# A change to a kernel

A Trainium2 kernel in raw Bass. Each change is traced through the code before it is run; then its result is given, and at the end why.

## The inputs

The reference program's inputs, by name, type and shape:

~~~text
x: float32 [2, 256, 128]
ctx_1024: float32 [2, 512, 128]
mask_BxS2_bk0: bool [2, 512]
L0_attn_Wq: float32 [128, 128]
L0_attn_Wk: float32 [128, 128]
L0_attn_Wv: float32 [128, 128]
L0_attn_Wp: float32 [128, 128]
L0_attn_bp: float32 [128]
L0_attn_conv_w: float32 [128, 3]
L0_attn_conv_b: float32 [128]
L0_xattn_Wq_c: float32 [128, 128]
L0_xattn_bq_c: float32 [128]
L0_xattn_Wk_s: float32 [128, 128]
L0_xattn_bk_s: float32 [128]
L0_xattn_Wv_s: float32 [128, 128]
L0_xattn_bv_s: float32 [128]
L0_xattn_Wq_s: float32 [128, 128]
L0_xattn_bq_s: float32 [128]
L0_xattn_Wk_c: float32 [128, 128]
L0_xattn_bk_c: float32 [128]
L0_xattn_Wv_c: float32 [128, 128]
L0_xattn_bv_c: float32 [128]
L0_xattn_Wg: float32 [128, 256]
L0_xattn_bg: float32 [128]
L0_ffn_gate_w: float32 [64, 128]
L0_ffn_gate_bias: float32 [64]
L0_ffn_eg_w: float32 [64, 64, 128]
L0_ffn_eu_w: float32 [64, 64, 128]
L0_ffn_ed_w: float32 [64, 128, 64]
L0_ffn_sg_w: float32 [128, 128]
L0_ffn_su_w: float32 [128, 128]
L0_ffn_sd_w: float32 [128, 128]
L1_attn_w_q: float32 [128, 16, 64]
L1_attn_w_k: float32 [128, 16, 64]
L1_attn_w_v: float32 [128, 16, 64]
L1_attn_w_o: float32 [128, 16, 64]
L1_xattn_Wq: float32 [128, 128]
L1_xattn_bq: float32 [128]
L1_xattn_Wk: float32 [128, 128]
L1_xattn_bk: float32 [128]
L1_xattn_Wv: float32 [128, 128]
L1_xattn_bv: float32 [128]
L1_xattn_Wo: float32 [128, 128]
L1_xattn_bo: float32 [128]
L1_ffn_router_w: float32 [8, 128]
L1_ffn_w_fc: float32 [8, 128, 512]
L1_ffn_b_fc: float32 [8, 512]
L1_ffn_w_proj: float32 [8, 512, 128]
L1_ffn_b_proj: float32 [8, 128]
~~~

## The kernel

This version passes the check below. Parts that the changes do not touch are left out, as marked.

~~~python
from contextlib import ExitStack
import numpy as np
import concourse.bass as bass
from concourse import mybir
F32 = mybir.dt.float32
F32R = mybir.dt.float32r
U8 = mybir.dt.uint8
ALU = mybir.AluOpType
ACT = mybir.ActivationFunctionType
AX = mybir.AxisListType.X
D = 128
NB = 2
S = 256
SC = 512
T = NB * S
C = NB * SC
TT = T // 128
HD = 8
NH = 16
E0, I0 = 64, 64
G0, TG0, K0 = 8, 4, 6
NP = E0 // 2
KQ = 64
HP = NH // 2
E1, H1, K1 = 8, 512, 2
HC = H1 // 128
NEG = -1.0e30
IDENT = [("ident", D)]
FRONT = [("xT", T), ("WkvT", 2 * D), ("WqT", D)]
LOCAL = [("conv", 4), ("blocks", D), ("heads", NH), ("x_tok", T), ("WpT", D)]
CROSS = [("ctxT", C), ("KsT_w", D), ("QsT_w", D), ("Vs_w", D), ("QcT_w", D), ("KcT_w", D), ("Vc_w", D),
         ("gate_w", 2 * D), ("cols", 5)]
ROUTE = [("gw", E0), ("reset8", TT * G0), ("reset64", TT * E0), ("rw", E1)]
HEADS = [("wo", NH * KQ), ("causal", 128), ("half", 2)]
MASKED = [("Kr_w", 4 * D), ("Qr_w", 4 * D), ("V_w", D), ("O_w", D), ("qb", 4), ("kb", 4), ("sel", 5)]
PACKS = {"ident": IDENT, "front": FRONT, "local": LOCAL, "cross": CROSS, "route": ROUTE, "heads": HEADS, "masked": MASKED}
ROWS = [("bp", D), ("bvs", D), ("bvc", D), ("gbias", E0), ("bv", D), ("bo", D)]
SEL_LO_Q, SEL_LO_K, SEL_MASK, SEL_MAX, SEL_MAXES = range(5)
REPS = 3
HROWS = 32
ROW_MAX, ROW_MASK = REPS * HD, REPS * HD + 1
# ... lines 42 to 48 stand in the diff
        hidden = ExitStack()
        late = ExitStack()
        late4 = ExitStack()
        late5 = ExitStack()
        late6 = ExitStack()
        def sb(name, shape, dt=F32, stack=ctx):
            return stack.enter_context(nc.sbuf_tensor(name, shape, dt))
        def sem(name):
            return ctx.enter_context(nc.semaphore(name))
        psum = ctx.enter_context(nc.psum_tensor("psum", [128, 8, 512], F32))
        pk = {n: sb("pk_" + n, [128, width(p)]) for n, p in PACKS.items() if n not in ("front", "local", "cross")}
        rowb = sb("rowb", [128, width(ROWS)])
        bpj = sb("bpj", [E1, D])
        maskb = sb("maskb", [128, C], U8)
        x_tok = sb("x_tok", [128, TT, D])
        res = sb("res", [128, TT, D])
        stats = sb("stats", [128, TT, 6])
        mv = sb("mv", [128, TT, 2])
        vare = sb("vare", [128, TT])
        rstd = sb("rstd", [128, TT])
        mhalf = sb("minus_half", [128, TT])
        one1 = sb("one", [128, 1])
        unused = sb("table_load_output", [128, 1])
        xT = sb("xT_f32", [128, T])
        xh = sb("xh", [128, T], F32R)
        xl = sb("xl", [128, T], F32R)
        identr = sb("identr", [128, 128], F32R)
        causr = sb("causr", [128, 128], F32R)
        KX = sb("k4_packed", [128, 4, C], F32R)
        Vf = sb("v4_packed", [128, C // 128 * NH * VW + HROWS - VW])
        Vx = Vf[:, 0:C // 128 * NH * VW].rearrange("p (c h w) -> p c h w", c=C // 128, h=NH)
        raw = sb("pair_raw", [128, 4, 512])
        whi = sb("pair_hi", [128, 4, 512], F32R)
        wlo = sb("pair_lo", [128, 4, 384], F32R)
        gwh = sb("gwh", [128, E0], F32R)
        gwl = sb("gwl", [128, E0], F32R)
# ... lines 85 to 87 left out
        sg = sb("silu_gate", [128, 2, T])
        h1 = sb("h_unweighted", [128, 2, T])
        score = sb("score", [128, TT, E0])
# ... lines 91 to 93 left out
        gt = sb("above", [128, TT * E0])
        eq = sb("equal", [128, TT * E0])
        cum = sb("equal_so_far", [128, TT * E0])
        selg = sb("selected", [128, TT * E0])
        wsum = sb("weight_sum", [128, TT])
        comb = sb("comb", [128, TT, E0])
# ... lines 100 to 115 left out
        ident = at["ident"]
        s_in = {n: sem("in_" + n) for n in [*PACKS, "rows", "bproj", "mask"]}
# ... lines 118 to 148 left out
        def norm_vector(dve, n, zz=Y):
# ... lines 150 to 161 left out
            for i in (0, 2):
                dve.tensor_scalar(x_tok[:, i, :], zz[:, i, :], mv[:, i, 0:1], rstd[:, i:i + 1],
                                  ALU.subtract, ALU.mult).then_inc(s_xn, 1)
# ... lines 165 to 169 left out
        def norm_tensor(pe, n):
            for i in range(TT):
                pe.wait_ge(s_xa if i % 2 else s_xn, n * 2 + i // 2 + 1)
                ins = pe.transpose(psum[:, (6, XB[n])[i // 2], i * 128:i * 128 + 128], x_tok[:, i, :], ident)
                if i % 2:
                    ins.then_inc(s_xT, 1)
        def norm_tiles(act, n):
            act.wait_ge(s_nm, n + 1)
            act.wait_ge(s_rstd, n + 1)
            for i in (1, 3):
                act.activation(x_tok[:, i, :], x_tok[:, i, :], ACT.Copy, scale=rstd[:, i:i + 1]).then_inc(s_xa, 1)
        def norm_scalar(act, n):
            norm_tiles(act, n)
            for h in range(2):
                act.wait_ge(s_xT, 2 * n + h + 1)
                c = slice(h * 256, h * 256 + 256)
                act.activation(xT[:, c] if n == 0 else xh[:, c], psum[:, (6, XB[n])[h], c], ACT.Copy).then_inc(s_xh, 1)
# ... lines 187 to 194 left out
        def residual_first(pe, r):
            pe.matmul(psum[:, 7, :], ident, r.rearrange("p t d -> p (t d)"), start=True, stop=False,
# ... lines 197 to 247 left out
        def stage0_tensor(pe):
# ... lines 249 to 272 left out
            for i in range(TT):
                ins = pe.transpose(psum[:, 0, i * 128:i * 128 + 128], att[:, i, :], ident)
# ... lines 275 to 296 left out
        def mask_rows(dve):
# ... lines 298 to 300 left out
            dstep(dve, dve.tensor_scalar(km[:], maskb[:], -NEG, NEG, ALU.mult, ALU.add))
            dve.tensor_scalar(kones[:], km[:], sel[:, SEL_MASK:SEL_MASK + 1], sel[:, SEL_MAXES:SEL_MAXES + 1],
                              ALU.mult, ALU.add).then_inc(s_mk, 1)
        def stage0_vector(dve):
# ... lines 305 to 315 left out
            dstep(dve, dve.tensor_scalar(loc[:], xs, cw[:, 1:2], cw[:, 3:4], ALU.mult, ALU.add))
            dstep(dve, dve.scalar_tensor_tensor(loc[:, :, 1:S], xs[:, :, 0:S - 1], cw[:, 0:1], loc[:, :, 1:S],
                                                ALU.mult, ALU.add))
            dstep(dve, dve.scalar_tensor_tensor(loc[:, :, 0:S - 1], xs[:, :, 1:S], cw[:, 2:3],
                                                loc[:, :, 0:S - 1], ALU.mult, ALU.add))
            dve.wait_ge(s_st, 1)
            dve.tensor_tensor(kvm[:, :, 0:D], state[:, :, 0:D],
                              at["blocks"].rearrange("p (o d) -> p o d", o=1).broadcast_to([128, NB, D]), ALU.mult)
            for b in range(NB):
                ins = dve.tensor_scalar(kvm[:, b, D:D + NH], at["heads"], state[:, b, D:D + 1], None, ALU.mult)
# ... lines 326 to 330 left out
            dve.tensor_tensor(att[:].rearrange("p t (h d) -> p t h d", h=NH),
                              num[:, :, 0:D].rearrange("p t (h d) -> p t h d", h=NH),
                              rden[:].rearrange("p t (h o) -> p t h o", o=1).broadcast_to([128, TT, NH, HD]),
                              ALU.mult).then_inc(s_att, 1)
# ... lines 335 to 338 left out
            dve.wait_ge(s_in["rows"], 16)
            dve.tensor_tensor(Vs[:], psum[:, 4:6, :].rearrange("p a (t d) -> p (a t) d", t=4),
                              at["bvs"].rearrange("p (o d) -> p o d", o=1).broadcast_to([128, 8, D]),
                              ALU.add).then_inc(s_cvd, 1)
        def stage0_scalar(act):
# ... lines 344 to 346 left out
            act.activation(v_one[:, :, 0:D], tiles(psum[:, 2, :]), ACT.Copy).then_inc(s_v, 1)
# ... lines 348 to 357 left out
        def stage0_pool(pool):
# ... lines 359 to 361 left out
            pool.wait_ge(s_in["ident"], 16)
            pool.tensor_tensor(identr[:], ident, one1[:].broadcast_to([128, 128]), ALU.mult).then_inc(s_ir, 1)
            pool.wait_ge(s_in["local"], 16)
            pool.wait_ge(s_in["rows"], 16)
            pool.tensor_tensor(res[:], tiles(at["x_tok"]),
                               at["bp"].rearrange("p (o d) -> p o d", o=1).broadcast_to([128, TT, D]),
# ... lines 368 to 403 left out
        def k4_pool(pool, n, part):
            if part == 0:
                pool.wait_ge(s_k4a, n + 1)
                pstep(pool, pool.tensor_tensor(
                    kxr[:, n % 4, :].bitcast(F32), kxr[:, n % 4, :].bitcast(F32),
                    at["sel"][:, SEL_LO_K:SEL_LO_K + 1].broadcast_to([128, 512]), ALU.mult))
# ... lines 410 to 418 left out
        def v4_scalar(act):
            for a in range(2):
                act.wait_ge(s_v4, a + 1)
                act.activation(vf[:, 4 * a:4 * a + 4, :, :],
                               psum[:, (4, 6)[a], :].rearrange("p (t h d) -> p t h d", t=4, h=NH),
                               ACT.Copy).then_inc(s_v4a, 1)
        def v4_pool(pool):
            pool.wait_ge(s_v4a, 2)
            pool.tensor_tensor(Vx[:, :, :, 0:HD], vf,
                               at["bv"].rearrange("p (o h d) -> p o h d", o=1, h=NH).broadcast_to([128, 8, NH, HD]),
# ... lines 429 to 471 left out
        def stage1_tensor(pe):
# ... lines 473 to 494 left out
            for i in range(TT):
                pe.wait_ge(s_n1, i + 1)
                for j in range(4):
                    bk = 3 + 2 * (i // 2) + j // 2
                    o_ = j % 2 * S + i % 2 * 128
                    ins = pe.transpose(psum[:, bk, o_:o_ + 128], P1[:, i, j * 128:j * 128 + 128], ident)
# ... lines 501 to 503 left out
            for k in range(8):
                pe.wait_ge(s_n2, k + 1)
                for j in range(2):
                    ins = pe.transpose(psum[:, BK2[k // 4 * 2 + j], k % 4 * 128:k % 4 * 128 + 128],
                                       P2[:, k, j * 128:j * 128 + 128], ident)
# ... lines 509 to 530 left out
            for i in range(TT):
                ins = pe.matmul(Y[:, i, :], gth[:, i * 128:i * 128 + 128], ident, start=False, stop=True,
# ... lines 533 to 538 left out
        def stage1_scalar(act):
# ... lines 540 to 551 left out
            for b in range(NB):
                act.wait_ge(s_t1, b + 1)
                act.activation(P1T[:, b, :, :].rearrange("p (a j) s -> p a (j s)", a=2),
                               psum[:, 3 + 2 * b:5 + 2 * b, :], ACT.Copy).then_inc(s_t1c, 1)
            stage2_early_scalar(act)
            act.wait_ge(s_o1, 1)
            act.activation(c2s[:], psum[:, 3, :], ACT.Copy).then_inc(s_o1c, 1)
            act.wait_ge(s_o2, 1)
            act.activation(s2c[:], psum[:, 4, :], ACT.Copy).then_inc(s_o2c, 1)
# ... lines 561 to 566 left out
        def stage1_vector(dve):
            dve.tensor_scalar(hbg[:], at["cols"][:, 4:5], 0.5, None, ALU.mult).then_inc(s_hbg, 1)
            for i in range(TT):
                dve.wait_ge(s_s1, i + 1)
                dstep(dve, dve.tensor_reduce(mx1[:, i:i + 1], psum[:, 3 + i, :], AX, ALU.max))
                dve.tensor_scalar(mx1[:, i:i + 1], mx1[:, i:i + 1], -SCALE1, None, ALU.mult).then_inc(s_m1, 1)
            dve.wait_ge(s_p1, 3)
            dve.tensor_tensor(Vc[:], tiles(psum[:, 2, :]),
                              at["bvc"].rearrange("p (o d) -> p o d", o=1).broadcast_to([128, TT, D]),
                              ALU.add).then_inc(s_p1v, 1)
            for k in range(4):
                dve.wait_ge(s_s2, k + 1)
                m = mx2[:, 2 * k:2 * k + 2]
                dstep(dve, dve.tensor_reduce(m, psum[:, BK2[k], :].rearrange("p (a s) -> p a s", a=2), AX, ALU.max))
                dve.tensor_scalar(m, m, -SCALE1, None, ALU.mult).then_inc(s_m2, 1)
            dve.wait_ge(s_e1, TT)
            dstep(dve, dve.reciprocal(sm1[:], sm1[:]))
            for i in range(TT):
                dve.tensor_scalar(P1[:, i, :], P1[:, i, :], sm1[:, i:i + 1], None, ALU.mult).then_inc(s_n1, 1)
            dve.wait_ge(s_e2, 8)
            dstep(dve, dve.reciprocal(sm2[:], sm2[:]))
            for k in range(8):
                dve.tensor_scalar(P2[:, k, :], P2[:, k, :], sm2[:, k:k + 1], 0.5, ALU.mult,
                                  ALU.mult).then_inc(s_n2, 1)
            for b in range(NB):
                dve.wait_ge(s_t2, b + 1)
                for j in range(2):
                    ins = dve.tensor_reduce(P2T[:, b, j, :], psum[:, BK2[2 * b + j], :].rearrange("p (s o) -> p s o", o=2),
                                            AX, ALU.add)
                ins.then_inc(s_t2c, 1)
            dve.wait_ge(s_o2c, 1)
            dve.wait_ge(s_o1c, 1)
            dstep(dve, dve.tensor_tensor(dif, c2s[:], s2c[:], ALU.subtract))
            dve.wait_ge(s_gt, 1)
            dstep(dve, dve.scalar_tensor_tensor(gth[:], gth[:], 1.0, dif, ALU.add, ALU.mult))
            dve.scalar_tensor_tensor(gth[:], gth[:], 0.5, s2c[:], ALU.mult, ALU.add).then_inc(s_mix, 1)
            norm_vector(dve, 1)
            norm_lo(dve, 1)
        def stage1_pool(pool):
            constants_pool(pool)
            for p in range(-1, 3):
                pair_lo(pool, p, p % 4)
            norm_pool(pool, 1)
# ... lines 610 to 615 stand in the diff
        Qrh = sb("q4_w_hi", [128, 4 * D], F32R, stack=late4)
        Qrl = sb("q4_w_lo", [128, 4 * D], F32R, stack=late4)
        xq = [sg[:, 0, :], sg[:, 1, :], h1[:, 0, :], h1[:, 1, :]]
        mxt = sb("max4", [128, 2, 2, 128], stack=late4)
        s_gu = [sem(f"pair_loaded_{i}") for i in range(4)]
        s_hhi = sem("pair_h_hi")
        s_hlo = sem("pair_h_lo")
        s_const = sem("rounded_constants")
        s_whi = sem("pair_hi_made")
        s_wlo = sem("pair_lo_made")
        s_lg = sem("logits")
        s_th = sem("logits_tanh")
        s_pg = sem("pair_gate")
        s_pu = sem("pair_up")
        s_pc = sem("pair_weights_spread")
        s_silu = sem("pair_silu")
        s_h1 = sem("pair_h_unweighted")
        s_h = sem("pair_h")
        s_d = sem("pair_down")
        s_c2 = sem("combine_weights")
        s_mT = sem("experts_sum_T_copied")
# ... lines 637 to 643 stand in the diff
            f = selg[:, 0:TT * n].rearrange("p (t e) -> p t e", t=TT)
            g_, e_, c_ = (a[:, 0:TT * n].rearrange("p (t e) -> p t e", t=TT) for a in (gt, eq, cum))
            for i in range(TT):
                ins = dve.max(m8[:, i, :], v[:, i, :])
            dstep(dve, ins)
            if pair:
                pair(dve)
            thr = m8[:, :, k - 1:k].broadcast_to([128, TT, n])
            dve.tensor_tensor(g_, v, thr, ALU.is_gt)
            dstep(dve, dve.tensor_tensor(e_, v, thr, ALU.is_equal))
            dve.tensor_tensor_scan(cum[:, 0:TT * n], reset, eq[:, 0:TT * n], 0.0, ALU.mult, ALU.add)
            dstep(dve, dve.tensor_reduce(cnt[:], g_, AX, ALU.add))
            dstep(dve, dve.tensor_scalar(cnt[:], cnt[:], -1.0, float(k), ALU.mult, ALU.add))
            dstep(dve, dve.tensor_tensor(c_, c_, bc(cnt[:], n), ALU.is_le))
            dstep(dve, dve.tensor_tensor(e_, e_, c_, ALU.mult))
            dstep(dve, dve.tensor_tensor(f, e_, g_, ALU.add))
            return f
        def normalised(dve, v, chosen, n, eps, done):
            c_ = comb[:].rearrange("p t e -> p (t e)")[:, 0:TT * n].rearrange("p (t e) -> p t e", t=TT)
            dstep(dve, dve.tensor_tensor(c_, v, chosen, ALU.mult))
            dstep(dve, dve.tensor_reduce(wsum[:], c_, AX, ALU.add))
            if eps:
                dstep(dve, dve.tensor_scalar(wsum[:], wsum[:], eps, None, ALU.add))
            dstep(dve, dve.reciprocal(wsum[:], wsum[:]))
# ... lines 668 to 682 stand in the diff
            pool.tensor_tensor(gwl[:], at["gw"], gwh[:].bitcast(F32), ALU.subtract)
            pstep(pool, pool.tensor_copy(rwh[:], at["rw"]))
            pool.tensor_tensor(rwl[:], at["rw"], rwh[:].bitcast(F32), ALU.subtract)
            pool.wait_ge(s_in["heads"], 16)
            pool.tensor_copy(causr[:], at["causal"]).then_inc(s_const, 1)
        def pair_lo(pool, p, slot):
            pool.wait_ge(s_whi, p + 2)
            pool.tensor_tensor(wlo[:, slot, :], raw[:, slot, 0:384], whi[:, slot, 0:384].bitcast(F32),
                               ALU.subtract).then_inc(s_wlo, 1)
        def stage2_pool(pool):
            for n in range(2, 4):
                k4_pool(pool, n, 0)
                k4_pool(pool, n, 1)
            for p in range(3, 11):
# ... lines 697 to 706 stand in the diff
        def pair_h_hi(act, p, par):
            if isinstance(p, int) and p < 0:
                act.wait_ge(s_h1, 1)
            else:
                act.wait_ge(s_h, p + 1)
# ... lines 712 to 717 stand in the diff
            act.wait_ge(s_h1, p)
# ... lines 719 to 725 stand in the diff
                           scale=0.5).then_inc(s_th, 1)
            act.wait_ge(s_pg, 1)
            act.activation(sg[:, 1, :], psum[:, 1, :], ACT.Silu).then_inc(s_silu, 1)
            pair_h_hi(act, -1, 1)
            pair_silu(act, 0, 0)
            v4_scalar(act)
            for n in range(4, 8):
# ... lines 733 to 745 stand in the diff
                    act.wait_ge(s_d, p + 1)
                    pair_hi(act, (p + 3) % 4, (p + 4) // 4)
                if p + 2 < NP:
                    pair_silu(act, p + 2, p % 2)
            act.wait_ge(s_d, NP + 1)
            act.activation(moeT[:], psum[:, 6, :], ACT.Copy).then_inc(s_mT, 1)
            norm_scalar(act, 2)
        def pair_h1(dve, p, par):
            dve.wait_ge(s_silu, p + 2)
            dve.wait_ge(s_pu, p + 2)
            dve.tensor_tensor(h1[:, par, :], psum[:, 2 + par, :], sg[:, par, :], ALU.mult).then_inc(s_h1, 1)
        def pair_h(dve, p, par):
# ... lines 758 to 763 stand in the diff
            dve.tensor_tensor(psum[:, 5, :], psum[:, 3, :], sg[:, 1, :], ALU.mult).then_inc(s_h1, 1)
        def pair_h_lo(dve, p, par):
            dve.wait_ge(s_hhi, p + 2)
            dve.tensor_tensor(hlo[:, par, :], psum[:, 4 + par, :], hhi[:, par, :].bitcast(F32),
                              ALU.subtract).then_inc(s_hlo, 1)
        def stage2_vector(dve):
            dve.wait_ge(s_th, 1)
            dve.wait_ge(s_in["route"], 16)
            dstep(dve, dve.tensor_scalar(score[:], score[:], 0.5, 0.5, ALU.mult, ALU.add))
            dstep(dve, dve.tensor_tensor(score[:], score[:],
                                         at["gbias"].rearrange("p (o e) -> p o e", o=1).broadcast_to([128, TT, E0]),
                                         ALU.add))
            by_group = score[:].rearrange("p t (g e) -> p (t g) e", g=G0)
            dstep(dve, dve.tensor_reduce(gsc[:].rearrange("p t g -> p (t g)"), by_group, AX, ALU.max))
            top_k(dve, gsc[:], G0, TG0, at["reset8"], pair_h_shared)
            dstep(dve, dve.tensor_tensor(by_group, by_group, bc(selg[:, 0:TT * G0], E0 // G0), ALU.mult))
            pair_h1(dve, 0, 0)
            chosen = top_k(dve, score[:], E0, K0, at["reset64"], lambda dve: pair_h_lo(dve, -1, 1))
            normalised(dve, score[:], chosen, E0, 1e-8, s_c2)
            dve.wait_ge(s_c2, 1)
            dstep(dve, dve.tensor_copy(combhl[:, :, 0:E0].bitcast(F32R), comb[:]))
# ... lines 785 to 801 stand in the diff
            pe.wait_ge(s_wlo, p + 2)
            if not isinstance(p, int) or p > 0:
                pe.wait_ge(s_h1, p)
            three(pe, psum[:, par, :], whi[:, slot, 0:128], wlo[:, slot, 0:128], xh[:], xl[:]).then_inc(s_pg, 1)
            three(pe, psum[:, 2 + par, :], whi[:, slot, 128:256], wlo[:, slot, 128:256], xh[:], xl[:]).then_inc(s_pu, 1)
        def pair_spread(pe, p, slot, par):
            pe.matmul(psum[:, 4 + par, :], whi[:, slot, 384:512], combT[:], start=True, stop=True).then_inc(s_pc, 1)
        def pair_down(pe, p, slot, par, first=False, last=False):
            pe.wait_ge(s_hlo, p + 2)
            three(pe, psum[:, 6, :], whi[:, slot, 256:384], wlo[:, slot, 256:384], hhi[:, par, :], hlo[:, par, :],
                  start=first, stop=last, skip=True).then_inc(s_d, 1)
        def stage2_tensor(pe):
            pe.wait_ge(s_xh, 4)
            pe.wait_ge(s_const, 1)
            for i in range(TT):
                t, o_ = slice(i * 128, i * 128 + 128), psum[:, 5, i * E0:i * E0 + E0]
                pe.matmul(o_, xh[:, t], gwh[:], start=True, stop=False)
                pe.matmul(o_, xh[:, t], gwl[:], start=False, stop=False)
                pe.wait_ge(s_xl, 1)
                ins = pe.matmul(o_, xl[:, t], gwh[:], start=False, stop=True)
            ins.then_inc(s_lg, 1)
            pair_gate_up(pe, -1, 3, 1)
            pair_gate_up(pe, 0, 0, 0)
            v4_tensor(pe)
            pe.wait_ge(s_v4a, 1)
            k4_tensor(pe, 4, 4)
            pe.wait_ge(s_v4a, 2)
            k4_tensor(pe, 5, 6)
            k4_tensor(pe, 6, 4)
            k4_tensor(pe, 7, 6)
            residual_first(pe, x_tok[:])
# ... lines 833 to 856 stand in the diff
            for i in range(TT):
                ins = pe.matmul(Y[:, i, :], moeT[:, i * 128:i * 128 + 128], ident, start=False, stop=True,
                                skip_group_check=True)
            ins.then_inc(s_y, 1)
            hold_clock(pe, 4, 13)
            norm_tensor(pe, 2)
            hold_clock(pe, 4, 2)
        UN = 2 * HP
        wsr = sb("head_w_raw", [128, HP, 384], stack=late)
        wsh = sb("head_w_hi", [128, HP, 384], F32R, stack=late)
        wsl = sb("head_w_lo", [128, HP, 384], F32R, stack=late)
        QS = sb("q_heads_scaled", [128, HP, T], stack=late)
        KS = sb("k_heads", [128, HP, T], stack=late)
        VS = sb("v_heads", [128, TT, HP, 128], stack=late)
        PP = sb("probs", [128, 3, 2, 384], stack=late)
        PT = sb("probs_T", [128, 2, 2, 384], stack=late)
        nmx = sb("minus_max", [128, 2, 4], stack=late)
        sums = sb("prob_sums", [128, 2, 4], stack=late)
        rsum = sb("prob_sums_inverse", [128, 2, 4], stack=late)
        OTs = sb("attended_T", [128, 2, S], stack=late)
        SCALE3 = 1.0 / float(np.sqrt(KQ))
        s_wsr = [sem(f"head_w_loaded_{i}") for i in range(HP)]
        s_ws = sem("head_w_split")
        s_jp = sem("heads_projected")
        s_ja = sem("heads_copied_act")
        s_jd = sem("heads_copied_dve")
        s_S = sem("head_scores")
        s_mx = sem("head_minus_max")
        s_ex = sem("head_exp")
        s_rs = sem("head_sums_inverted")
        s_nr = sem("head_probs_normed")
# ... lines 888 to 895 left out
        PROJ = FIRST + [("v", TT + i) for i in range(TT)]
        PBANK = [j % 6 for j in range(len(FIRST))] + [4, 5, 6, 4]
        by_act = [kind == "q" or (kind == "v" and n in (0, 2)) for kind, n in PROJ]
        def copied(j):
            return (s_ja, sum(by_act[:j + 1])) if by_act[j] else (s_jd, j + 1 - sum(by_act[:j + 1]))
        def stage3_sync(sp):
# ... lines 902 to 905 left out
            for p in range(HP):
                sp.dma_start(wsr[:, p, :], heads_w[p, :, :]).then_inc(s_wsr[p], 16)
# ... lines 908 to 911 left out
        def head_norm(pool, u):
            w = u % 3
            pool.wait_ge(s_rs, u + 1)
            pool.tensor_tensor(PP[:, w, :, 0:256], PP[:, w, :, 0:256], bc(rsum[:, u % 2, 0:2], 256), ALU.mult)
            pool.tensor_tensor(PP[:, w, :, 256:384], PP[:, w, :, 256:384], bc(rsum[:, u % 2, 2:4], 128),
                               ALU.mult).then_inc(s_nr, 1)
# ... lines 918 to 932 left out
        def head_project(pe, j):
            kind, n = PROJ[j]
# ... lines 935 to 939 left out
            if kind == "v":
# ... lines 941 to 948 left out
            else:
                w = slice(0, 128) if kind == "q" else slice(128, 256)
# ... lines 951 to 955 left out
        def head_scores(pe, u):
# ... lines 957 to 965 left out
            for h in range(2):
                pe.matmul(psum[:, k + h, 128:384], identr[:],
                          causr[:].rearrange("p (o m) -> p o m", o=1).broadcast_to([128, 2, 128]),
# ... lines 969 to 978 left out
        def head_turn(pe, u):
# ... lines 980 to 986 left out
            for h in range(2):
                pe.transpose(psum[:, 4 + h, 0:128], PP[:, w, h, 256:384], ident)
                pe.transpose(psum[:, 4 + h, 128:256], PP[:, w, h, 0:128], ident)
                ins = pe.transpose(psum[:, 4 + h, 256:384], PP[:, w, h, 128:256], ident)
# ... lines 991 to 1047 left out
        def stage3_scalar(act):
            load_table(act, ACT.Exp)
            for j, (kind, n) in enumerate(PROJ):
                if by_act[j]:
                    act.wait_ge(s_jp, j + 1)
                    if kind == "q":
                        act.activation(QS[:, n, :], psum[:, PBANK[j], :], ACT.Copy, scale=SCALE3).then_inc(s_ja, 1)
                    else:
                        act.activation(VS[:, n % TT, n // TT * 4:n // TT * 4 + 4, :],
                                       psum[:, PBANK[j], :].rearrange("p (a d) -> p a d", a=4),
                                       ACT.Copy).then_inc(s_ja, 1)
# ... lines 1059 to 1061 left out
        def head_copy(dve, j):
            kind, n = PROJ[j]
            dve.wait_ge(s_jp, j + 1)
            if kind == "k":
# ... lines 1066 to 1137 left out
        def stage4_pool(pool):
            pool.wait_ge(s_xn, 4 * 2)
            pool.wait_ge(s_xa, 4 * 2)
            pool.tensor_tensor(res[:], x_tok[:],
                               at["bo"].rearrange("p (o d) -> p o d", o=1).broadcast_to([128, TT, D]),
# ... lines 1143 to 1188 left out
        def q4_turn(pe, s):
            pe.wait_ge(s_xm, min(4 * s + 5, 4 * STEPS) if s else 4)
            for i in range(2):
                ins = pe.transpose(psum[:, 0 if s else 7, i * 128:i * 128 + 128], mxt[:, s % 2, i, :], ident)
# ... lines 1193 to 1223 left out
        def v4_turn(pe, t):
# ... lines 1225 to 1228 left out
            for i in range(TT):
                ins = pe.transpose(psum[:, 2, i * 128:i * 128 + 128], OS[:, i * 128:i * 128 + 128], ident)
            ins.then_inc(s_xr, 1)
        def stage4_tensor(pe):
# ... lines 1233 to 1268 left out
            for i in range(TT):
                ins = pe.transpose(psum[:, 0, i * 128:i * 128 + 128], att4[:, i, :], ident)
# ... lines 1271 to 1280 left out
        def stage4_scalar(act):
# ... lines 1282 to 1287 left out
            def o_copy(t):
                act.wait_ge(s_xp, 4 * t + 4)
                act.activation(OS[:], psum[:, 6, :], ACT.Copy).then_inc(s_xc, 1)
# ... lines 1291 to 1301 left out
            act.activation(aT4[:], psum[:, 0, :], ACT.Copy).then_inc(s_x4c, 1)
            norm_scalar(act, 4)
        def stage4_vector(dve):
            dve.wait_ge(s_mz, 1)
            def q_split(t):
                dve.wait_ge(s_qe, t + 1)
                dve.scalar_tensor_tensor(Yq[:, t, :], rq[:, t, :].bitcast(F32), at["sel"][:, SEL_LO_Q:SEL_LO_Q + 1],
                                         xq[t], ALU.mult, ALU.add).then_inc(s_qy, 1)
            def maxima(m):
# ... lines 1311 to 1314 left out
                rows = mxt[:, s % 2, i, :].rearrange("p (h r) -> p h r", h=4)
                dve.tensor_reduce(rows[:, 2 * pair:2 * pair + 2, ROW_MAX], psum[:, 2 * (m % 2):2 * (m % 2) + 2, :], AX,
                                  ALU.max).then_inc(s_xm, 1)
            def put_max(s):
# ... lines 1319 to 1322 left out
                dve.scalar_tensor_tensor(Qx[:, t, q], psum[:, 0 if s else 7, 0:S], at["sel"][:, SEL_MAX:SEL_MAX + 1],
                                         Yq[:, t, q].bitcast(F32), ALU.mult, ALU.add).then_inc(s_xq, 1)
            def norm_heads(t):
                dve.wait_ge(s_xr, t + 1)
                dstep(dve, dve.reciprocal(rs4[:], O4[:, :, :, HD]))
                dve.tensor_tensor(att4[:, :, t * 32:t * 32 + 32].rearrange("p t (h d) -> p t h d", h=4),
                                  O4[:, :, :, 0:HD],
                                  rs4[:].rearrange("p t (h o) -> p t h o", o=1).broadcast_to([128, TT, 4, HD]),
                                  ALU.mult).then_inc(s_xo, 1)
# ... lines 1332 to 1364 left out
        fch = whi[:, 0:2, :]
# ... lines 1366 to 1386 left out
        def load_up(sp, e, slot):
            sp.dma_start(upr[:, slot, :], up_w[e, :, :]).then_inc(s_up[slot], 16)
        def load_down(sp, e, slot):
            sp.dma_start(dnr[:, slot, :], down_w[e, :, :]).then_inc(s_dn[slot], 16)
        def stage5_sync(sp):
# ... lines 1392 to 1396 left out
            with sp.Fori(0, E1 // 2 - 1) as it:
                for j in range(2):
                    sp.wait_ge(s_fb, it * 2 + j + 1)
                    load_up(sp, it * 2 + j + 2, j)
                    sp.wait_ge(s_pj, it * 2 + j + 1)
                    load_down(sp, it * 2 + j + 2, j)
        def expert_split(pool, e, par, turn):
            pool.wait_ge(s_up[par], turn * 16 + 16)
            pool.tensor_tensor(fch[:, par, :], upr[:, par, 0:H1], one1[:].broadcast_to([128, H1]),
                               ALU.mult).then_inc(s_fh, 1)
            pool.wait_ge(s_fh, e + 1)
            pool.tensor_tensor(fcl[:, par, :], upr[:, par, 0:H1], fch[:, par, :].bitcast(F32),
                               ALU.subtract).then_inc(s_fl, 1)
            pool.tensor_tensor(fcb[:, par, :], upr[:, par, H1:H1 + HC], one1[:].broadcast_to([128, HC]),
                               ALU.mult).then_inc(s_fb, 1)
        def stage5_pool(pool):
            expert_split(pool, 0, 0, 0)
            expert_split(pool, 1, 1, 0)
            with pool.Fori(0, E1 // 2 - 1) as it:
                for j in range(2):
                    pool.wait_ge(s_ge, it * 8 + j * 4 + 4)
                    expert_split(pool, it * 2 + j + 2, j, it + 1)
            norm_pool(pool, 5)
        def expert_up(pe, e, par, first=False):
            pe.wait_ge(s_fl, e + 1)
            for c in range(HC):
# ... lines 1423 to 1425 left out
                three(pe, psum[:, c, :], fch[:, par, w], fcl[:, par, w], xh[:], xl[:]).then_inc(s_fc, 1)
        def expert_down(pe, e, par, turn):
            pe.wait_ge(s_dn[par], turn * 16 + 16)
            pe.wait_ge(s_ge, e * 4 + 4)
            pe.wait_ge(s_ac, e if isinstance(e, int) else e + 1)
            for i in range(TT):
                for c in range(HC):
                    ins = pe.matmul(psum[:, 4 + par, i * 128:i * 128 + 128], hT[:, par, c, i * 128:i * 128 + 128],
                                    dnr[:, par, c * D:c * D + D], start=c == 0, stop=c == HC - 1)
            ins.then_inc(s_pj, 1)
        def stage5_tensor(pe):
# ... lines 1437 to 1443 left out
            with pe.Fori(0, E1 // 2 - 1) as it:
                for j in range(2):
                    expert_up(pe, it * 2 + j + 1, 1 - j)
                    expert_down(pe, it * 2 + j, j, it)
            pe.wait_ge(s_c5, 1)
            for i in range(TT):
                ins = pe.transpose(psum[0:E1, 6, i * 128:i * 128 + 128], comb5[:, i, :], ident)
# ... lines 1451 to 1454 left out
            pe.wait_ge(s_in["bproj"], 16)
# ... lines 1456 to 1459 left out
        def expert_gelu(act, e, par):
            act.wait_ge(s_fb, e + 1)
            for c in range(HC):
                act.wait_ge(s_fc, e * 4 + c + 1)
                act.activation(hT[:, par, c, :], psum[:, c, :], ACT.Gelu_apprx_tanh,
                               bias=fcb[:, par, c:c + 1]).then_inc(s_ge, 1)
        def stage5_scalar(act):
# ... lines 1467 to 1470 left out
            with act.Fori(0, E1 // 2 - 1) as it:
                for j in range(2):
                    expert_gelu(act, it * 2 + j + 1, 1 - j)
            act.wait_ge(s_c5t, 1)
            act.activation(cT5[:], psum[0:E1, 6, :], ACT.Copy).then_inc(s_c5c, 1)
            expert_gelu(act, E1 - 1, 1)
            norm_tiles(act, 5)
        def expert_add(dve, e, par):
            dve.wait_ge(s_ac, e + 1)
            dve.wait_ge(s_pj, e + 1)
            for i in range(TT):
                ins = dve.scalar_tensor_tensor(acc[:, i, :], psum[:, 4 + par, i * 128:i * 128 + 128],
                                               comb5e[:, i, e, :], acc[:, i, :], ALU.mult, ALU.add)
            ins.then_inc(s_ac, 1)
        comb5 = comb[:].rearrange("p t e -> p (t e)")[:, 0:TT * E1].rearrange("p (t e) -> p t e", t=TT)
        comb5e = comb[:].rearrange("p t e -> p (t e)")[:, 0:TT * E1].rearrange("p (t e o) -> p t e o", t=TT, o=1)
        def stage5_vector(dve):
# ... lines 1488 to 1495 left out
            dstep(dve, dve.tensor_tensor(p5[:], p5[:], bc(mx5[:], E1), ALU.mult))
# ... lines 1497 to 1499 left out
            with dve.Fori(0, E1 // 2 - 1) as it:
                for j in range(2):
                    expert_add(dve, it * 2 + j, j)
# ... lines 1503 to 1513 left out
        def _(sp):
            for n in ("front", "ident", "local"):
                sp.dma_start(pk[n][:], packs[n]).then_inc(s_in[n], 16)
            sp.dma_start(rowb[:], rows.broadcast_to([128, width(ROWS)])).then_inc(s_in["rows"], 16)
            sp.dma_start(maskb[:], maskin.broadcast_to([128, C])).then_inc(s_in["mask"], 16)
            sp.dma_start(bpj[:], bproj).then_inc(s_in["bproj"], 16)
            for n in ("cross", "masked", "route", "heads"):
                sp.dma_start(pk[n][:], packs[n]).then_inc(s_in[n], 16)
# ... lines 1522 to 1561 left out
def kernel(**inputs):
# ... lines 1563 to 1590 left out
    pair = (np.arange(NP)[:, None, None] * 2 + part[None, None, :] // I0)
    expert = part[None, :, None] % E0
    spread = (expert == pair).astype(f)
    up = lambda w: w.reshape(NP, 2 * I0, D).transpose(0, 2, 1)
    down = g["L0_ffn_ed_w"].reshape(NP, 2, D, I0).transpose(0, 1, 3, 2).reshape(NP, 2 * I0, D)
# ... lines 1596 to 1599 left out
    wo = g["L1_attn_w_o"].reshape(D, HP, 2 * KQ).transpose(2, 1, 0).reshape(128, -1)
    reset = lambda n: np.broadcast_to((np.arange(TT * n) % n != 0).astype(f), (128, TT * n))
    parts = {
        "xT": g["x"].reshape(T, D).T, "WqT": g["L0_attn_Wq"].T,
        "WkvT": np.concatenate([g["L0_attn_Wk"].T, g["L0_attn_Wv"].T], 1),
        "conv": np.concatenate([g["L0_attn_conv_w"], col(g["L0_attn_conv_b"])], 1),
        "blocks": blocks, "heads": heads_of, "ident": np.eye(128, dtype=f),
        "x_tok": tok(g["x"].reshape(T, D)), "WpT": g["L0_attn_Wp"].T,
        "ctxT": g["ctx_1024"].reshape(C, D).T,
        "KsT_w": g["L0_xattn_Wk_s"].T, "QsT_w": g["L0_xattn_Wq_s"].T, "Vs_w": g["L0_xattn_Wv_s"].T,
        "QcT_w": g["L0_xattn_Wq_c"].T, "KcT_w": g["L0_xattn_Wk_c"].T, "Vc_w": g["L0_xattn_Wv_c"].T,
        "gate_w": np.concatenate([g["L0_xattn_Wg"][:, :D].T, g["L0_xattn_Wg"][:, D:].T], 1),
        "cols": np.stack([g["L0_xattn_" + n] for n in ("bk_s", "bq_s", "bq_c", "bk_c", "bg")], 1),
        "gw": g["L0_ffn_gate_w"].T, "reset8": reset(G0), "reset64": reset(E0), "rw": g["L1_ffn_router_w"].T,
        "wo": wo, "causal": causal, "half": half,
        "Kr_w": packed_w(g["L1_xattn_Wk"]), "Qr_w": packed_w(g["L1_xattn_Wq"]),
        "V_w": g["L1_xattn_Wv"].T, "O_w": g["L1_xattn_Wo"].T,
        "qb": packed_b(g["L1_xattn_bq"]) + sel[:, SEL_MASK:SEL_MASK + 1], "kb": packed_b(g["L1_xattn_bk"]), "sel": sel,
    }
    arrays = {"pack_" + n: np.ascontiguousarray(np.concatenate([parts[k] for k, _ in p], axis=1))
              for n, p in PACKS.items()}
    arrays["rows"] = np.concatenate([g[k] for k in (
        "L0_attn_bp", "L0_xattn_bv_s", "L0_xattn_bv_c", "L0_ffn_gate_bias", "L1_xattn_bv", "L1_xattn_bo")])[None]
    arrays["bproj"] = np.ascontiguousarray(g["L1_ffn_b_proj"])
    arrays["mask_in"] = np.ascontiguousarray(g["mask_BxS2_bk0"]).reshape(1, C)
    arrays["pairs_w"] = np.concatenate([shared[None], routed], axis=0)
    arrays["up_w"] = np.concatenate([g["L1_ffn_w_fc"], g["L1_ffn_b_fc"].reshape(E1, HC, 128).transpose(0, 2, 1)], axis=2)
    arrays["down_w"] = np.ascontiguousarray(
        g["L1_ffn_w_proj"].reshape(E1, HC, 128, D).transpose(0, 2, 1, 3).reshape(E1, 128, -1))
    arrays["heads_w"] = np.ascontiguousarray(qkv)
    nc = bacc.Bacc("TRN2", target_bir_lowering=False, num_devices=1)
# ... lines 1631 to 1638 stand in the diff
~~~

## The check

Each version is built for the chip and then run in the instruction-level simulator with its race detector on. The run must end, and the outputs must be finite and agree with the reference within bounds. A version can fail by a data race, a semaphore race, a deadlock, NaN or inf, wrong values, a read of memory that it has not written, or a refusal by the build. The simulator fills memory that was never written with NaN and refuses most reads of bytes that still belong to an earlier tile.

## Change 1, to the kernel above

~~~diff
--- before.py
+++ after.py
@@ -42,7 +42,7 @@
 VW = HD + 1
 def width(pack):
     return sum(n for _, n in pack)
-def build(nc, packs, rows, bproj, maskin, pairs_w, heads_w, up_w, down_w, out):
+def build(nc, packs, rows, bproj, maskin, pairs_w, heads_w, up_w, down_w, weights_t, out):
     with ExitStack() as ctx:
         early = ExitStack()
         early_last = ExitStack()
@@ -610,6 +610,8 @@
         early_last.close()
         hhi = sb("h_hi", [128, 2, T], F32R, stack=hidden)
         hlo = sb("h_lo", [128, 2, T], F32R, stack=hidden)
+        wsp = sb("weights_spread", [128, 4, T], stack=hidden)
+        c32 = sb("combine_T_f32", [E0, T], stack=hidden)
         hidden.close()
         early.close()
         PS4 = 12
@@ -637,7 +639,9 @@
         s_comb = sem("combine_weights_split")
         s_cT = sem("combine_weights_T")
         s_combT = sem("combine_weights_T_copied")
-        LOOPS = (NP - 4) // 4
+        s_wsp = [sem(f"weights_spread_{i}") for i in range(4)]
+        s_wt = sem("weights_T_stored")
+        LOOPS = (NP - 8) // 4
         def bc(ap, n):
             return ap.rearrange("p (a o) -> p a o", o=1).broadcast_to([128, ap.shape[1], n])
         def top_k(dve, v, n, k, reset, pair=None):
@@ -668,15 +672,33 @@
             dve.tensor_tensor(c_, c_, bc(wsum[:], n), ALU.mult).then_inc(done, 1)
         def load_pair(sp, p, slot):
             sp.dma_start(raw[:, slot, :], pairs_w[p + 1, :, :]).then_inc(s_gu[slot], 16)
+        def load_pair_weights(sp, p, slot):
+            sp.dma_start(raw[:, slot, 0:384], pairs_w[p + 1, :, 0:384]).then_inc(s_gu[slot], 16)
+        def load_spread(sp, p, slot):
+            for a in range(2):
+                sp.dma_start(wsp[a * I0:a * I0 + I0, slot, :],
+                             weights_t[2 * p + a, :, :].broadcast_to([I0, T])).then_inc(s_wsp[slot], 16)
         def stage2_sync(sp):
             for p in range(-1, 3):
                 load_pair(sp, p, p % 4)
+            sp.wait_ge(s_wlo, 1)
+            load_pair(sp, 3, 3)
+            for p in range(4, 7):
+                sp.wait_ge(s_wlo, p - 2)
+                load_pair_weights(sp, p, p % 4)
+            sp.wait_ge(s_combT, 1)
+            sp.dma_start(weights_t.rearrange("e o t -> e (o t)"), c32[:]).then_inc(s_wt, 16)
+            sp.wait_ge(s_wt, 16)
+            for p in range(4, 8):
+                load_spread(sp, p, p % 4)
             with sp.Fori(0, LOOPS) as it:
                 for j in range(4):
-                    sp.wait_ge(s_wlo, it * 4 + j + 1)
-                    load_pair(sp, it * 4 + j + 3, (j + 3) % 4)
+                    sp.wait_ge(s_wlo, it * 4 + j + 5)
+                    load_pair_weights(sp, it * 4 + j + 7, (j + 3) % 4)
+                    sp.wait_ge(s_h, it * 4 + j + 5)
+                    load_spread(sp, it * 4 + j + 8, j)
             sp.wait_ge(s_wlo, NP - 3)
-            load_pair(sp, NP - 1, (NP - 1) % 4)
+            load_pair_weights(sp, NP - 1, (NP - 1) % 4)
         def constants_pool(pool):
             pool.wait_ge(s_in["route"], 16)
             pstep(pool, pool.tensor_copy(gwh[:], at["gw"]))
@@ -697,10 +719,10 @@
                 pair_lo(pool, p, p % 4)
                 k4_pool(pool, 4 + (p - 3) // 2, (p - 3) % 2)
             v4_pool(pool)
-            with pool.Fori(0, LOOPS - 3) as it:
+            with pool.Fori(0, LOOPS - 2) as it:
                 for j in range(4):
                     pair_lo(pool, it * 4 + j + 11, (j + 3) % 4)
-            for p in range(4 * LOOPS - 1, NP):
+            for p in range(NP - 5, NP):
                 pair_lo(pool, p, p % 4)
             stage3_early_pool(pool)
             norm_pool(pool, 2)
@@ -712,6 +734,9 @@
             act.activation(hhi[:, par, :], psum[:, 4 + par, :], ACT.Copy).then_inc(s_hhi, 1)
         def pair_hi(act, slot, turn):
             act.wait_ge(s_gu[slot], turn * 16 + 16)
+            act.activation(whi[:, slot, 0:384], raw[:, slot, 0:384], ACT.Copy).then_inc(s_whi, 1)
+        def pair_hi_spread(act, slot, turn):
+            act.wait_ge(s_gu[slot], turn * 16 + 16)
             act.activation(whi[:, slot, :], raw[:, slot, :], ACT.Copy).then_inc(s_whi, 1)
         def pair_silu(act, p, par):
             act.wait_ge(s_pg, p + 2)
@@ -719,7 +744,7 @@
             act.activation(sg[:, par, :], psum[:, par, :], ACT.Silu).then_inc(s_silu, 1)
         def stage2_early_scalar(act):
             for p in range(-1, 3):
-                pair_hi(act, p % 4, 0)
+                pair_hi_spread(act, p % 4, 0)
         def stage2_scalar(act):
             act.wait_ge(s_lg, 1)
             act.activation(score[:], psum[:, 5, 0:TT * E0].rearrange("p (t e) -> p t e", t=TT), ACT.Tanh,
@@ -733,13 +758,23 @@
                 k4_scalar(act, n, (4, 6)[n % 2])
             pair_silu(act, 1, 1)
             act.wait_ge(s_cT, 1)
+            act.activation(c32[:], psum[0:E0, 5, :], ACT.Copy).then_inc(s_combT, 1)
+            act.wait_ge(s_cT, 2)
             act.activation(combT[:], psum[:, 4, :], ACT.Copy).then_inc(s_combT, 1)
+            for p in range(4):
+                pair_h_hi(act, p, p % 2)
+                act.wait_ge(s_d, p + 1)
+                if p == 0:
+                    pair_hi_spread(act, 3, 1)
+                else:
+                    pair_hi(act, (p + 3) % 4, 1)
+                pair_silu(act, p + 2, p % 2)
             with act.Fori(0, LOOPS) as it:
                 for j in range(4):
-                    pair_h_hi(act, it * 4 + j, j % 2)
-                    act.wait_ge(s_d, it * 4 + j + 1)
-                    pair_hi(act, (j + 3) % 4, it + 1)
-                    pair_silu(act, it * 4 + j + 2, j % 2)
+                    pair_h_hi(act, it * 4 + j + 4, j % 2)
+                    act.wait_ge(s_d, it * 4 + j + 5)
+                    pair_hi(act, (j + 3) % 4, it + 2)
+                    pair_silu(act, it * 4 + j + 6, j % 2)
             for p in range(NP - 4, NP):
                 pair_h_hi(act, p, p % 2)
                 if p + 3 < NP:
@@ -758,6 +793,15 @@
             dve.wait_ge(s_pc, p + 1)
             dve.wait_ge(s_h1, p + 2)
             dve.tensor_tensor(psum[:, 4 + par, :], psum[:, 4 + par, :], h1[:, par, :], ALU.mult).then_inc(s_h, 1)
+        def pair_h1_psum(dve, p, par):
+            dve.wait_ge(s_silu, p + 2)
+            dve.wait_ge(s_pu, p + 2)
+            dve.wait_ge(s_hlo, p)
+            dve.tensor_tensor(psum[:, 4 + par, :], psum[:, 2 + par, :], sg[:, par, :], ALU.mult).then_inc(s_h1, 1)
+        def pair_h_weighted(dve, p, par, slot, turn):
+            dve.wait_ge(s_wsp[slot], turn * 32 + 32)
+            dve.wait_ge(s_h1, p + 2)
+            dve.tensor_tensor(psum[:, 4 + par, :], psum[:, 4 + par, :], wsp[:, slot, :], ALU.mult).then_inc(s_h, 1)
         def pair_h_shared(dve):
             dve.wait_ge(s_silu, 1)
             dve.wait_ge(s_pu, 1)
@@ -785,17 +829,27 @@
             dve.tensor_tensor(combhl[:, :, E0:2 * E0], comb[:], combhl[:, :, 0:E0], ALU.subtract).then_inc(s_comb, 1)
             pair_h1(dve, 1, 1)
             pair_h(dve, 0, 0)
+            for p in range(2):
+                pair_h_lo(dve, p, p % 2)
+                pair_h(dve, p + 1, (p + 1) % 2)
+                pair_h1(dve, p + 2, p % 2)
+            pair_h_lo(dve, 2, 0)
+            pair_h(dve, 3, 1)
+            pair_h1_psum(dve, 4, 0)
+            pair_h_lo(dve, 3, 1)
+            pair_h_weighted(dve, 4, 0, 0, 0)
+            pair_h1_psum(dve, 5, 1)
             with dve.Fori(0, LOOPS) as it:
                 for j in range(4):
-                    pair_h_lo(dve, it * 4 + j, j % 2)
-                    pair_h(dve, it * 4 + j + 1, (j + 1) % 2)
-                    pair_h1(dve, it * 4 + j + 2, j % 2)
+                    pair_h_lo(dve, it * 4 + j + 4, j % 2)
+                    pair_h_weighted(dve, it * 4 + j + 5, (j + 1) % 2, (j + 1) % 4, it + (j + 1) // 4)
+                    pair_h1_psum(dve, it * 4 + j + 6, j % 2)
             for p in range(NP - 4, NP):
                 pair_h_lo(dve, p, p % 2)
                 if p + 1 < NP:
-                    pair_h(dve, p + 1, (p + 1) % 2)
+                    pair_h_weighted(dve, p + 1, (p + 1) % 2, (p + 1) % 4, (p - 3) // 4)
                 if p + 2 < NP:
-                    pair_h1(dve, p + 2, p % 2)
+                    pair_h1_psum(dve, p + 2, p % 2)
             norm_vector(dve, 2)
             norm_lo(dve, 2)
         def pair_gate_up(pe, p, slot, par):
@@ -833,24 +887,30 @@
             pair_gate_up(pe, 1, 1, 1)
             pair_gate_up(pe, 2, 2, 0)
             pe.wait_ge(s_k4a, 8)
+            pe.wait_ge(s_c2, 1)
+            for i in range(TT):
+                ins = pe.transpose(psum[0:E0, 5, i * 128:i * 128 + 128], comb[:, i, :], ident)
+            ins.then_inc(s_cT, 1)
             pe.wait_ge(s_comb, 1)
             for i in range(TT):
                 ins = pe.transpose(psum[:, 4, i * 128:i * 128 + 128], combhl[:, i, :], ident)
             ins.then_inc(s_cT, 1)
             pair_down(pe, -1, 3, 1, first=True)
-            pe.wait_ge(s_combT, 1)
+            pe.wait_ge(s_combT, 2)
             pair_spread(pe, 0, 0, 0)
             hold_clock(pe, 5, 7)
             pair_spread(pe, 1, 1, 1)
+            for p in range(4):
+                pair_down(pe, p, p, p % 2)
+                if p < 2:
+                    pair_spread(pe, p + 2, p + 2, p % 2)
+                pair_gate_up(pe, p + 3, (p + 3) % 4, (p + 1) % 2)
             with pe.Fori(0, LOOPS) as it:
                 for j in range(4):
-                    pair_down(pe, it * 4 + j, j, j % 2)
-                    pair_spread(pe, it * 4 + j + 2, (j + 2) % 4, j % 2)
-                    pair_gate_up(pe, it * 4 + j + 3, (j + 3) % 4, (j + 1) % 2)
+                    pair_down(pe, it * 4 + j + 4, j, j % 2)
+                    pair_gate_up(pe, it * 4 + j + 7, (j + 3) % 4, (j + 1) % 2)
             for p in range(NP - 4, NP):
                 pair_down(pe, p, p % 4, p % 2, last=p == NP - 1)
-                if p + 2 < NP:
-                    pair_spread(pe, p + 2, (p + 2) % 4, p % 2)
                 if p + 3 < NP:
                     pair_gate_up(pe, p + 3, (p + 3) % 4, (p + 1) % 2)
             pe.wait_ge(s_mT, 1)
@@ -1631,8 +1691,9 @@
     aps = {n: nc.dram_tensor(n, a.shape, mybir.dt.from_np(a.dtype), kind="ExternalInput").ap()
            for n, a in arrays.items()}
     out = nc.dram_tensor("out", (T, D), F32, kind="ExternalOutput").ap()
+    weights_t = nc.dram_tensor("combine_weights_t", (E0, 1, T), F32, kind="Internal").ap()
     build(nc, {n: aps["pack_" + n] for n in PACKS}, aps["rows"], aps["bproj"], aps["mask_in"],
-          aps["pairs_w"], aps["heads_w"], aps["up_w"], aps["down_w"],
+          aps["pairs_w"], aps["heads_w"], aps["up_w"], aps["down_w"], weights_t,
           out.rearrange("(t p) d -> p t d", p=128))
     r = run_bass_kernel_spmd(nc, [arrays], core_ids=[0])
     return r.results[0]["out"].reshape(NB, S, D)
~~~

### Trace

1. The diff, in order.
 - `build` takes `weights_t`, a new DRAM tensor `(E0, 1, T)`.
 - `hidden` gains `wsp` [128,4,512] (8 KiB) and `c32` [64,512] (2 KiB).
 - New semaphores: `s_wsp` (4) and `s_wt`. `LOOPS` goes from 7 to 6.
 - Sync: pairs 4..31 load only columns 0:384. `c32` is stored to DRAM and spread rows are loaded back.
 - Pool: only the loop bounds change.
 - Act: `pair_hi` covers 384 columns and `pair_hi_spread` 512. A `c32` copy is added and pairs 0..3 are peeled.
 - DVE: `pair_h1_psum` and `pair_h_weighted` serve pairs 4..31, on PSUM banks 2..5.
 - PE: the transposes of `comb` go to bank 5. `pair_spread` remains only for pairs 0..3.
 - Kernel: `weights_t` is declared `Internal`.

2. Loads of `raw`. `pair_lo(p)` raises `s_wlo` to p+2, so refilling a slot with pair p needs pair p-4, which is `s_wlo` = p-2.
 - Pair 3 waits 1. Pairs 4..6 wait 2..4 through `sp.wait_ge(s_wlo, p - 2)`.
 - In the loop, it=0 j=0 waits 5 and loads pair 7 into slot 3. At it=3 j=2 it waits 19 and loads pair 21 into slot 1. At it=5 j=3 it waits 28 and loads pair 30 into slot 2.
 - The tail waits 29 for pair 31, slot 3.
 All agree. `pair_lo` waits for `s_whi`, so the Act read of the slot is finished too.

3. Load turns on Act. `pair_hi_spread(act, 3, 1)` waits 32 on slot 3, which has held pairs -1 and 3. Peeled p=1..3 converts pairs 4..6 in slots 0..2 at turn 1. Loop it=0 converts pair 7 (slot 3, turn 2) and pair 8 (slot 0, turn 2). The last trip converts pair 30, slot 2, turn 7. The tail gives pair 31 turn `(28 + 4) // 4` = 8. Pair p sits at turn p//4, or (p+1)//4 in slot 3, so the counts close.

4. Does anyone read columns 384:512 that are no longer refreshed? `pair_spread` reads `whi[:, slot, 384:512]`, now only for pairs 0..3. Pairs 0..2 are made in `stage2_early_scalar` and pair 3 in the peel, all with the 512-wide copy. Spread 3 is issued at PE p=1, after `pair_gate_up` of pair 3 at p=0 waited `s_wlo` 5, hence after `s_whi`. `pair_lo` uses only 0:384. No stale column is consumed.

5. Pool: `LOOPS - 2` = 4 trips cover pairs 11..26, then `range(NP - 5, NP)` covers 27..31. The old bounds gave 7-3 = 4 trips and a start of 27. Identical.

6. Bank 5 under the new transposes. Earlier users are the logits, read by Act for tanh, and the shared product: `pair_h_shared` writes it, Act copies it to `hhi`, and `pair_h_lo(dve, -1, 1)` reads it. Can PE overwrite it too early? PE waits `s_c2` 1, incremented by the last instruction of `normalised`. `pair_h_lo(-1)` runs inside the preceding `top_k`, after `s_hhi` 1. The Trainium skill on PSUM states that the VectorE queue is strict FIFO, and several `dstep` waits lie between that read and the increment. The `hhi` copy is ordered through `s_hhi`, and the tanh read through `s_th`. `k4_tensor` uses 4 and 6 and is covered by `s_k4a` 8.

7. Leaving bank 5: Act waits `s_cT` 1, copies `psum[0:E0, 5, :]` to `c32`, raises `s_combT` to 1, waits `s_cT` 2, copies bank 4 and raises it to 2. PE waits `s_combT` 2 before spread 0 in bank 4 and spread 1 in bank 5. Both reads are done. Sync waits only for 1, which the `c32` copy alone supplies. The transpose of `comb[:, i, :]` is [128,64] to [64,128], four in one 2 KiB bank, all fp32.

8. DRAM round trip. `c32` goes to `weights_t`, then `sp.wait_ge(s_wt, 16)`, then the loads; the Trainium skill on DMA says full completion means landed data, which that wait gives. Row 2p+a is broadcast to partitions 64a..64a+63. The host's `spread` selects expert `2p + part // I0`, the same row. Each [1,T] row broadcast to [64,T] has the form of the `rows` load.

9. `wsp` turns. Two DMAs add 32 per slot and turn. Weighted 4 uses slot 0 turn 0. In the loop, it=0 j=0 uses pair 5, slot 1, turn 0. At j=3 it uses pair 8, slot 0, turn 1. The last trip uses pair 28, slot 0, turn 6. In the tail, pair 29 gets (28-3)//4 = 6 and pair 31 gets 27//4 = 6, slot 3. Reloading slot j with pair it*4+j+8 waits `s_h` it*4+j+5, which is weighted pair it*4+j+4, the previous reader. The final reload is pair 31 after `s_h` 28. Waiting for 32 means that both halves landed, and neither can run ahead into the next turn.

10. Banks 4 and 5 with two DVE writes. `pair_h1_psum(p)` waits `s_hlo` p, which `pair_h_lo(p-2)` supplies, since pair q raises it to q+2. For p=4, `pair_h_lo(2)` comes first on DVE; for p=5, `pair_h_lo(3)`; for p=6, `pair_h_lo(4)`. Act's copy of pair p-2 precedes through `s_hhi`. `pair_h_weighted` waits `s_h1` p+2, the count of its own pair, so the in-place read follows the write. Act reads only after `s_h` p+1. Meanwhile Act may read the other parity's bank, never this one. Each instruction has one PSUM input and an fp32 output, as the PSUM rules allow. PE's last write to these banks is spread 2 or 3, consumed by `pair_h(2)` or `pair_h(3)`.

11. Gate, up, hidden and slots. `s_h1` still rises once per pair, so `pe.wait_ge(s_h1, p)` frees banks par and 2+par from pair p-2. The same count protects `sg`. `whi` refill of pair p+3 follows `s_d` p+1, the down of pair p-1. `hhi[par]` for p+2 is rewritten after `s_d` p+2, the down of p. Tail p=28..31 preserves these. DVE lists 0..31 once each: the last loop trip does low 27, weighted 28 and first product 29; the tail supplies the rest.

12. Could sync and the engines wait in a ring? Sync needs `s_wlo` 1..4, produced in `stage1_pool`, then `s_combT` 1, which does not depend on `wsp`. In the loop it loads pair 7 before requiring `s_h` 5. Weighted 4 needs spread row 4, already loaded, and gate/up of pair 4, loaded earlier. In general trip j needs pair 4+j while pair 7+j is issued. No ring appears.

13. Placement: `wsp` and `c32` lie above `hlo`, and later `late` tensors may cover them. Which addresses meet depends on left-out lines, as do the stage 3 early writes and the total number of semaphores. The Sync loads into `wsr` follow the last pair load with left-out waits between. Nothing printed shows a clash; this stays the open risk. Growth is 10 KiB with no total to form.

14. No fault follows from the printed lines. The riskiest new access is DVE's in-place product in banks 4 and 5, closed by `dve.wait_ge(s_hlo, p)` and `dve.wait_ge(s_h1, p + 2)`. The forecast is a pass, with a race over reused SBUF bytes as the remaining doubt.

Verdict before the run: it passes the check (chance of passing: 76 in 100).

### Result

The version failed with a data race.

~~~text
RaceCondition: Single-core race (core 0)
WRITE(h_hi) without proper synchronization with prior op READ(h_hi) which is PE instruction #476, but this WRITE is only synchronized with PE instructions through #474.
Prior Instruction I-679 :  PE Matmult out=[dt.float32@psum_set+3072:[[4096, 128], [1, 512]]] in=[dt.float32r@h_hi_set+512:[[1024, 128], [1, 512]], dt.float32r@pair_lo_set+640:[[1536, 128], [1, 128]]] start_tensor_calc=False stop_tensor_calc=False tile_size=(128, 128) tile_position=(0, 0) 
Current Instruction I-3198 : ACT Activation wait:S[pair_h]>=32 out=[dt.float32r@h_hi_set+512:[[1024, 128], [1, 512]]] in=[dt.float32@psum_set+2560:[[4096, 128], [1, 512]], 0, 1, 0] func=ActivationFunctionType.Copy  update:S[pair_h_hi]++1
~~~

## Trying a fix

I-3198 is Act's `pair_h_hi` of pair 31: it waits `pair_h` 32 and overwrites `hhi[:, 1, :]`. The prior operation, PE #476, reads that half with `wlo` at 640 = 384 + 256, slot 1, so it belongs to `pair_down` of pair 29. Act's order reaches only PE #474, likely the end of `pair_gate_up` for pair 31. In the tail `s_d` is waited only under `if p + 3 < NP`, at p=28. Formerly `pair_spread` of 31 followed down 29 and reached Act through `s_pc` and `s_h`; the change removed that link. Pair 30 stays covered: `pair_silu` of 31 waits `s_pg` 33, raised after down 28. The repair must supply `s_d` 31 before pair 31. An unconditional tail wait does so, and through `s_hhi` also orders the rewrite of `hlo`.

~~~diff
--- before.py
+++ after.py
@@ -778,6 +778,6 @@
             for p in range(NP - 4, NP):
                 pair_h_hi(act, p, p % 2)
+                act.wait_ge(s_d, p + 1)
                 if p + 3 < NP:
-                    act.wait_ge(s_d, p + 1)
                     pair_hi(act, (p + 3) % 4, (p + 4) // 4)
                 if p + 2 < NP:
~~~

At p=30 Act now waits `s_d` 31, the end of down 29, before writing the half for pair 31. Down 29 needs only `s_hlo` 31, supplied from `s_hhi` 31 already raised at p=29; the wait for 32 at p=31 needs pair 30 alone, so no ring forms. No count or byte changes. The remaining doubt is a race hidden behind this one, where stage 3 tensors may reuse the bytes of `wsp`. Chance of passing: 83 in 100.

The patched version passed the check.

The pass bears out that the missing `s_d` wait was the only fault the check could find; the patched version was not run on a chip. It cures the fault. Only the wait for 31 at p=30 is needed: `pair_silu` already implies 30 at p=29, and 32 at p=31 comes before the final wait for `s_d` 33. It gives up no part of the change. `act.wait_ge(s_d, 31)` before pair 31 alone would also do.

## Why change 1 failed

The message gives the rule: Act's write of `h_hi` for pair 31 must be ordered after PE's read of the same half in down 29. The Trainium skill's architecture page says engines are ordered only by semaphores, unsynced access being a real hazard. Before the change, `dve.wait_ge(s_pc, p + 1)` in `pair_h` carried that order; `pair_h_weighted` waits `s_wsp` in its place, and that count says nothing of down 29. A chip lacks the order too. Several DVE instructions and an Act copy separate down 29's release from the write, so wrong values would need PE to fall behind all of them (inferred, not run).

The trace in hindsight. Step 11 failed. It says "`hhi[par]` for p+2 is rewritten after `s_d` p+2, the down of p. Tail p=28..31 preserves these." That holds in the loop, where `act.wait_ge(s_d, it * 4 + j + 5)` runs on every trip; in the tail it had to be checked trip by trip, and the condition `if p + 3 < NP:` was in print there.

Step 10 found new waits in the DVE helpers but never listed what left with `pair_h`: `dve.wait_ge(s_pc, p + 1)`, shown as context just above `pair_h1_psum`. Step 4 treated the dropped `pair_spread` calls as a question of data only, though each also carried PE's progress to DVE and Act. Step 14's pass fell with step 11. The remaining doubt of steps 13 and 14, reused SBUF bytes, brought no failure in the patched version.

To carry over. When a change drops a wait, as here where a load replaces a producer on PE, list every buffer whose reuse was ordered through it (here `s_pc` for `h_hi`, and for `h_lo` behind it), and run the loop's tail separately wherever its own waits sit under a condition.
